# A change to a kernel

A Trainium2 kernel in Tile. Each change is traced through the code before it is run; then its result is given, and at the end why.

## The inputs

The reference program's inputs, by name, type and shape:

~~~text
x: float32 [8, 64, 256]
ctx_1024: float32 [8, 1024, 256]
L0_xattn_cos: float32 [1024, 32]
L0_xattn_sin: float32 [1024, 32]
L0_xattn_ln_lat_g: float32 [256]
L0_xattn_ln_lat_b: float32 [256]
L0_xattn_ln_ctx_g: float32 [256]
L0_xattn_ln_ctx_b: float32 [256]
L0_xattn_Wq: float32 [256, 1024]
L0_xattn_Wkv: float32 [256, 2048]
L0_xattn_Wo: float32 [1024, 256]
L0_xattn_bo: float32 [256]
L0_attn_Wqk: float32 [256, 512]
L0_attn_bqk: float32 [512]
L0_attn_Wgate: float32 [256, 16]
L0_attn_bgate: float32 [16]
L0_attn_Wproj: float32 [256, 256]
L0_attn_bproj: float32 [256]
L0_ffn_gate_w: float32 [256, 8]
L0_ffn_w1: float32 [8, 256, 512]
L0_ffn_b1: float32 [8, 512]
L0_ffn_ln1_g: float32 [8, 512]
L0_ffn_ln1_b: float32 [8, 512]
L0_ffn_w2: float32 [8, 512, 256]
L0_ffn_b2: float32 [8, 256]
L0_ffn_ln_g: float32 [256]
L0_ffn_ln_b: float32 [256]
L1_xattn_Wq: float32 [256, 256]
L1_xattn_bq: float32 [256]
L1_xattn_Wk: float32 [256, 256]
L1_xattn_bk: float32 [256]
L1_xattn_Wv: float32 [256, 256]
L1_xattn_bv: float32 [256]
L1_xattn_Wo: float32 [256, 256]
L1_xattn_bo: float32 [256]
L1_attn_lmlg: float32 [256]
L1_attn_theta: float32 [256]
L1_attn_last_conv_init: float32 [256]
L1_attn_ln_w: float32 [256]
L1_attn_ln_b: float32 [256]
L1_attn_w1: float32 [256, 1024]
L1_attn_b1: float32 [1024]
L1_attn_w2: float32 [1024, 256]
L1_attn_b2: float32 [256]
L1_ffn_W1: float32 [8, 256, 1024]
L1_ffn_b1: float32 [8, 1024]
L1_ffn_W2: float32 [8, 1024, 256]
L1_ffn_b2: float32 [8, 256]
L1_ffn_gate_W: float32 [256, 8]
L1_ffn_shared_W: float32 [256, 256]
L1_ffn_shared_b: float32 [256]
L1_ffn_gamma: float32 [256]
L1_ffn_beta: float32 [256]
~~~

## The kernel

This version passes the check below. Parts that the changes do not touch are left out, as marked.

~~~python
from contextlib import ExitStack
import numpy as np
import concourse.bass as bass
import concourse.tile as tile
from concourse import mybir
from concourse.masks import make_identity
F32 = mybir.dt.float32
FR = mybir.dt.float32r
H = mybir.dt.float16
I32 = mybir.dt.int32
U32 = mybir.dt.uint32
AF = mybir.ActivationFunctionType
ALU = mybir.AluOpType
AX = mybir.AxisListType
PS = bass.MemoryType.PSUM
B, N, D, S = 8, 64, 256, 1024
NT = 4
EPS = 1e-5
E11 = float(np.float32(np.exp(11.0)))
EM11 = float(np.float32(np.exp(-11.0)))
_PP = {}
_ncol = 0
# ... lines 23 to 28 left out
NPP = _ncol
_RR = {n: i for i, n in enumerate(("x0_bo", "a0_bkn", "a0_bp", "f0_g2", "f0_b2", "x1_bo", "a1_b2",
                                   "f1_sb", "f1_gam", "f1_bet"))}
NRR = len(_RR)
class K:
    def __init__(self, ctx, tc, a):
        self.ctx, self.tc, self.nc, self.a = ctx, tc, tc.nc, a
        self.uid = 0
        self.rrt = {}
        self.stop = None
    def pool(self, name, bufs, stack=None, space=None, side=None):
        kw = {} if space is None else {"space": space}
        if space is not bass.MemoryType.DRAM:
            kw["reuse_waits"] = "tile"
        return (stack or self.ctx).enter_context(self.tc.tile_pool(name=name, bufs=bufs, side=side, **kw))
    def t(self, pool, shape, dt, tag, bufs=None):
        self.uid += 1
        return pool.tile(shape, dt, tag=tag, name=f"{tag}_{self.uid}", bufs=bufs)
    def mm3(self, out, pairs, first=True, last=True):
        nc = self.nc
        n = len(pairs)
        for i, ((ah, al), (bh, bl)) in enumerate(pairs):
            nc.tensor.matmul(out, ah, bh, start=(first and i == 0), stop=False)
            nc.tensor.matmul(out, ah, bl, start=False, stop=False)
            nc.tensor.matmul(out, al, bh, start=False, stop=(last and i == n - 1))
    def rsqrt(self, pool, y, var, k):
        v = self.nc.vector
        w = self.t(pool, [128, 4, k], F32, f"rsq{k}")
        ve, vh, t = w[:, 0], w[:, 1], w[:, 2]
        v.tensor_scalar(ve, var, EPS, None, ALU.add)
        v.tensor_scalar(t.bitcast(I32), ve.bitcast(I32), 1, None, ALU.arith_shift_right)
        v.tensor_scalar(y.bitcast(I32), t.bitcast(I32), -1.0, float(0x5F3759DF), ALU.mult, ALU.add)
        v.tensor_scalar(vh, ve, -0.5, None, ALU.mult)
        for _ in range(3):
            v.tensor_tensor(t, y, y, ALU.mult)
            v.tensor_tensor(t, t, vh, ALU.mult)
            v.scalar_tensor_tensor(y, t, 1.5, y, ALU.add, ALU.mult)
    def ln(self, pool, out, x, dim=D):
        v = self.nc.vector
        st = self.t(pool, [128, 6], F32, "lnst")
        mv = self.t(pool, [128, 2], F32, "lnmv")
        r = self.t(pool, [128, 1], F32, "lnr")
        v.bn_stats(st, x)
        v.bn_aggr(mv, st)
        self.rsqrt(pool, r, mv[:, 1:2], 1)
        v.tensor_scalar(out, x, mv[:, 0:1], r, ALU.subtract, ALU.mult)
    def ln4(self, pool, outs, xs):
        v = self.nc.vector
        n = len(xs)
        st = self.t(pool, [128, n, 6], F32, "l4st")
        mv = self.t(pool, [128, n, 2], F32, "l4mv")
        r = self.t(pool, [128, n], F32, "l4r")
        for i in range(n):
            v.bn_stats(st[:, i], xs[i])
            v.bn_aggr(mv[:, i], st[:, i])
        self.rsqrt(pool, r, mv[:, :, 1], n)
        for i in range(n):
            v.tensor_scalar(outs[i], xs[i], mv[:, i, 0:1], r[:, i:i + 1], ALU.subtract, ALU.mult)
    def pp(self, name, i=0, w=1):
        o = _PP[name][0] + i
        return self.ppt[:, o:o + w]
    def load_rr(self, pool, *names, tag=None):
        for i, n in enumerate(names):
            self.rrt[n] = self.t(pool, [128, 256], F32, f"{tag}{i}" if tag else "rr_" + n)
            self.nc.scalar.dma_start(self.rrt[n], self.a["rr"][_RR[n]].partition_broadcast(128))
    def rr(self, name):
        return self.rrt[name]
    def run(self):
        nc, tc, a = self.nc, self.tc, self.a
        cp = self.cp = self.pool("const", 1)
        self.ident = cp.tile([128, 128], F32, name="ident")
        make_identity(nc, self.ident)
        self.identh = cp.tile([128, 128], H, name="identh")
        nc.vector.tensor_copy(self.identh, self.ident)
        self.ppt = cp.tile([128, NPP], F32, name="ppt")
# ... lines 104 to 107 left out
        for t in range(NT):
            nc.sync.dma_start(a["out"][t * 128:(t + 1) * 128, :], x[t])
    def tpose_split(self, psp, tag, nat, hi, lo, col, scale=None, bias=None, tmp=None, ftag="tps_f"):
        nc = self.nc
        ps = self.t(psp, [128, 2, 128], F32, tag)
# ... lines 113 to 124 left out
    def phase1(self):
        nc, tc, a = self.nc, self.tc, self.a
        v = nc.vector
        st = ExitStack()
        c1 = self.pool("p1c", 1, st)
        w1 = self.pool("p1w", 2, st)
        dr = self.pool("p1d", 1, st, bass.MemoryType.DRAM)
# ... lines 132 to 135 left out
        cosT = c1.tile([128, S], F32, name="cosT")
        sinT = c1.tile([128, S], F32, name="sinT")
        wkh = c1.tile([128, 4, 2, 256], FR, name="wkh")
        wkl = c1.tile([128, 4, 2, 256], FR, name="wkl")
        wvh = c1.tile([128, 2, 1024], H, name="wvh")
        wvl = c1.tile([128, 2, 1024], H, name="wvl")
        woh = c1.tile([128, 8, 256], H, name="woh")
        wol = c1.tile([128, 8, 256], H, name="wol")
        betak = c1.tile([128, 8], F32, name="betak")
        betav = c1.tile([128, 8], F32, name="betav")
        g32 = c1.tile([128, 2], F32, name="g32")
        XNh = [c1.tile([128, 258], FR, name=f"XNh{i}") for i in range(16)]
        XNl = [c1.tile([128, 256], FR, name=f"XNl{i}") for i in range(16)]
        qd = [dr.tile([B, 128, 2, 256], H, name=f"qd{g}") for g in range(4)]
        raws = {}
        def load_ctx(b):
            raw = self.t(c1, [128, 8, 256], F32, "raw")
            src = a["ctx"][b].rearrange("(c p) d -> p c d", p=128)
            for i in range(2):
                nc.sync.dma_start(raw[:, 4 * i:4 * i + 4], src[:, 4 * i:4 * i + 4])
            raws[b] = raw
        def load_w(src):
            r = self.t(w1, [128, 2, 256], F32, "sr")
            nc.scalar.dma_start(r, src)
            return r
        def load_wk(g):
            return load_w(a["x0_wk"][:, g * 256:(g + 1) * 256].rearrange("(k p) f -> p k f", p=128))
# ... lines 163 to 189 left out
        def prep_norm(b, c, mv, r):
            raw = raws[b]
            i = (b * 8 + c) % 16
            v.tensor_scalar(raw[:, c], raw[:, c], mv[:, c, 0:1], r[:, c:c + 1], ALU.subtract, ALU.mult)
        def prep_xn(b, c):
            raw = raws[b]
            i = (b * 8 + c) % 16
            nc.scalar.copy(XNh[i][:, 0:256], raw[:, c])
            nc.gpsimd.tensor_tensor(XNl[i], raw[:, c], XNh[i][:, 0:256].bitcast(F32), ALU.subtract)
        CTs = {}
        def prep_tp(b, hf, k):
            raw = raws[b]
            if k == 0:
                CTs[b, hf] = (self.t(w1, [128, 2, 512], FR, "cth", bufs=3), self.t(w1, [128, 2, 512], FR, "ctl", bufs=3))
            th, tl = CTs[b, hf]
            ps = self.t(pm, [128, 512], F32, "m")
            for c in range(4):
                nc.tensor.transpose(ps[:, c * 128:(c + 1) * 128], raw[:, hf * 4 + c, k * 128:(k + 1) * 128], self.ident)
            nc.scalar.copy(th[:, k], ps)
            v.tensor_tensor(tl[:, k], ps, th[:, k].bitcast(F32), ALU.subtract)
# ... lines 210 to 233 left out
        def kfin(u, hf):
            c0, t1 = kst.pop((u, hf))
            sl = slice(hf * 512, hf * 512 + 512)
            rs = self.t(w1, [128, 4, 512], H, "rs")
            nc.scalar.copy(rs[:, 0], c0)
            nc.scalar.copy(rs[:, 1], t1)
            nc.gpsimd.tensor_tensor(rs[:, 2], c0, rs[:, 0], ALU.subtract)
            nc.gpsimd.tensor_tensor(rs[:, 3], t1, rs[:, 1], ALU.subtract)
            for h in range(4):
                nc.sync.dma_start(KSs[u][:, h, sl], rs[h * 32:(h + 1) * 32])
        Qu = {}
        def load_q(u):
            b, g = units[u]
            Qu[u] = self.t(w1, [128, 2, 4, 64], H, "qu", bufs=3)
            nc.sync.dma_start(Qu[u].rearrange("p a h n -> p a (h n)"), qd[g][b])
        Ps = {}
        def qk(s):
            u, c2 = s // 4, s % 4
            KS, Q = KSs[u], Qu[u]
# ... lines 253 to 262 left out
        def psplit(s):
            e = Ps[s]
            ph = self.t(w1, [128, 2, 2, 128], FR, "ph", bufs=4)
            pl = self.t(w1, [128, 2, 2, 128], FR, "pl", bufs=4)
            nc.scalar.copy(ph, e)
            v.tensor_tensor(pl, e, ph.bitcast(F32), ALU.subtract)
            Ps[s] = (ph, pl)
        Os = {}
        def av(s):
            u, c2 = s // 4, s % 4
            b, g = units[u]
            if c2 == 0:
                Os[u] = [self.t(po, [128, 258], F32, f"o{pp}") for pp in range(2)]
            O = Os[u]
            ph, pl = Ps.pop(s)
            for cc in range(2):
                c = c2 * 2 + cc
                i = (b * 8 + c) % 16
                for pp in range(2):
                    nc.tensor.matmul(O[pp], ph[:, cc, pp], XNh[i], start=(c == 0), stop=False)
                    nc.tensor.matmul(O[pp][:, 0:256], ph[:, cc, pp], XNl[i], start=False, stop=False)
                    nc.tensor.matmul(O[pp], pl[:, cc, pp], XNh[i], start=False, stop=(c == 7))
        tails = {}
        def tail_a(u):
            O = Os.pop(u)
            on2 = self.t(w1, [128, 2, 256], F32, "on2")
            for pp in range(2):
                rd = self.t(w1, [128, 1], F32, "rd")
                v.reciprocal(rd, O[pp][:, 256:257])
                nc.scalar.activation(on2[:, pp], O[pp][:, 0:256], AF.Copy, scale=rd)
            tails[u] = on2
        def tail_b(u):
            on2 = tails[u]
            ps = self.t(pm, [128, 2, 2, 128], F32, "m")
            for pp in range(2):
                for k in range(2):
                    nc.tensor.transpose(ps[:, k, pp], on2[:, pp, k * 128:(k + 1) * 128], self.ident)
            oh = self.t(w1, [128, 2, 2, 128], H, "oh", bufs=1)
            ol = self.t(w1, [128, 2, 2, 128], H, "ol", bufs=1)
            nc.scalar.copy(oh, ps)
            v.tensor_tensor(ol, ps, oh, ALU.subtract)
            tails[u] = (oh, ol)
# ... lines 305 to 323 left out
        def beta(dst, j0, w):
            bp = self.t(pm, [128, 256], F32, "m")
            for k in range(2):
                nc.tensor.matmul(bp, brep[:, k], w[:, k], start=(k == 0), stop=(k == 1))
            d = self.t(w1, [128, 2, 128], F32, "e")
            v.tensor_tensor(d, bp.rearrange("p (a b) -> p a b", a=2), self.ident.unsqueeze(1).broadcast_to([128, 2, 128]), ALU.mult)
            v.tensor_reduce(dst[:, j0:j0 + 2], d, AX.X, ALU.add)
        def wk_split(g):
            w = wkr.pop(g)
            for k in range(2):
                nc.scalar.activation(wkh[:, g, k], w[:, k], AF.Copy, scale=self.pp("ctx_g", k))
                v.scalar_tensor_tensor(wkl[:, g, k], w[:, k], self.pp("ctx_g", k), wkh[:, g, k].bitcast(F32), ALU.mult, ALU.subtract)
            beta(betak, g * 2, w)
# ... lines 337 to 369 left out
        def queries(g):
            stg = self.t(w1, [128, B, 2, 4, 64], H, "KS", bufs=3)
            for h in range(4):
                wr = self.t(w1, [128, 2, 128], F32, "wqr")
                c0 = (g * 4 + h) * 128
                nc.sync.dma_start(wr, a["x0_wq"][:, c0:c0 + 128].rearrange("(k p) f -> p k f", p=128))
                wh = self.t(w1, [128, 2, 128], FR, "wqh")
                wl = self.t(w1, [128, 2, 128], FR, "wql")
                nc.scalar.copy(wh, wr)
                nc.gpsimd.tensor_tensor(wl, wr, wh.bitcast(F32), ALU.subtract)
                q = self.t(pk, [128, 8, 64], F32, "k")
                self.mm3(q, [((wh[:, k], wl[:, k]), (lth[:, k, :], ltl[:, k, :])) for k in range(2)])
                nc.scalar.copy(stg[:, :, 0, h], q)
                v.tensor_tensor(stg[:, :, 1, h], q, stg[:, :, 0, h], ALU.subtract)
            nc.sync.dma_start(qd[g].rearrange("b p a x -> p b (a x)"), stg.rearrange("p b a h n -> p b (a h n)"))
# ... lines 385 to 397 left out
        xb = []
# ... lines 399 to 403 left out
        def wv_split(q):
            wr = load_w(a["x0_wv"][:, q * 256:(q + 1) * 256].rearrange("(k p) f -> p k f", p=128))
            for k in range(2):
                o = slice(q * 256, q * 256 + 256)
                nc.scalar.activation(wvh[:, k, o], wr[:, k], AF.Copy, scale=g32[:, k:k + 1])
                v.scalar_tensor_tensor(wvl[:, k, o], wr[:, k], g32[:, k:k + 1], wvh[:, k, o], ALU.mult, ALU.subtract)
            beta(betav, q * 2, wr)
        def wo_split(q):
            wr = load_w(a["x0_wo"][q * 256:(q + 1) * 256, :].rearrange("(j p) f -> p j f", p=128))
            o = slice(q * 2, q * 2 + 2)
            nc.scalar.activation(woh[:, o], wr, AF.Copy, scale=64.0)
            v.scalar_tensor_tensor(wol[:, o], wr, 64.0, woh[:, o], ALU.mult, ALU.subtract)
# ... lines 416 to 419 left out
        NU = len(units)
# ... lines 421 to 480 left out
        return out
    def x0_out(self, pm, ot, woh, wol, xb, out):
        t = len(out)
        ps = self.t(pm, [128, 256], F32, "m")
        self.mm3(ps, [((ot[0][:, j], ot[1][:, j]), (woh[:, j], wol[:, j])) for j in range(8)])
        xt = self.t(self.xp, [128, 256], F32, f"x{t}")
        self.nc.vector.scalar_tensor_tensor(xt, ps, 1.0 / 64, xb[t], ALU.mult, ALU.add)
        out.append(xt)
# ... lines 489 to 549 left out
    def view(hl, off, a, b):
        return tuple(x[:, off:off + a * b].rearrange("p (a b) -> p a b", a=a) for x in hl)
    def small_split(self, pool, tag, shape, src, tmp=None, ttag=None):
        nc = self.nc
        raw = self.t(tmp or pool, shape, F32, ttag or tag + "r")
        nc.sync.dma_start(raw, src)
        hl = self.t(pool, [shape[0], 2] + list(shape[1:]), FR, tag)
        hi, lo = hl[:, 0], hl[:, 1]
        nc.scalar.copy(hi, raw)
        nc.gpsimd.tensor_tensor(lo, raw, hi.bitcast(F32), ALU.subtract)
        return hi, lo
    @staticmethod
    def drain(*gs):
        for g in gs:
            for _ in g:
                pass
    def phase2(self, x):
        nc, tc, a = self.nc, self.tc, self.a
        iota = self.cp.tile([128, 8], F32, name="iota8")
        nc.gpsimd.iota(iota, [[1, 8]], base=0, channel_multiplier=0, allow_small_or_imprecise_dtypes=True)
        self.iota8 = iota
        nstop = 9 if self.stop is None else int(self.stop)
        with ExitStack() as st:
            self.pA = self.pool("ps_A", 2, st, PS)
            self.ph = self.pool("ps_h", 2, st, PS)
            self.sm = self.pool("small", 2, st)
            self.R = self.pool("ring", 2, st)
            self.dr = self.pool("p2d", 1, st, bass.MemoryType.DRAM)
            skv = ExitStack()
            self.kvp = self.pool("kvp", 1, skv, side="right")
            self.kv_init()
            with ExitStack() as sa:
                self.pmm = self.pool("ps_mm", 2, sa, PS)
                if nstop >= 1:
                    with ExitStack() as s2:
                        x = self.attn0(x, s2)
                for b in range(self.KV0):
                    self.drain(self.kv(b))
                if nstop >= 2:
                    with ExitStack() as s2:
                        x = self.moe0(x, s2)
            if nstop >= 3:
                self.pmm = self.pool("ps_po", 1, st, PS)
                self.pops = self.pool("ps_ops", 1, st, PS)
                self.a1_init(st)
                x1 = Xattn1(self, st)
                xa, xb = [], []
                kvs = (p for b in range(self.KV0, B) for p in self.kv(b))
                for s, _ in enumerate(x1.run(x)):
                    for _ in range(self.KVR):
                        next(kvs, None)
                    if s == 0:
                        a1g = self.a1_half(x1.out, 0, (self.ph, "h"), (self.pops, "ops"), xa)
                    if nstop > 3 and len(x1.out) >= 2:
                        for _ in range(self.A1R):
                            next(a1g, None)
# ... lines 606 to 613 left out
                with tc.high_priority():
                    self.drain(self.a1_half(x1.out, 1, (self.pA, "A"), (self.pmm, "mm"), xb))
                    if nstop == 4:
                        return xa + xb
                for e in range(self.NB, self.NA):
                    self.drain(m1.job(e, (0,)))
                with tc.high_priority():
                    m1.pre(1, xb, self.pA, "A")
                for e in range(self.NA, 8):
                    self.drain(m1.job(e, (0, 1)))
                m1.post(0)
                for e in range(self.NA):
                    self.drain(m1.job(e, (1,)))
                m1.post(1)
                return [m1.out[t] for t in range(NT)]
            skv.close()
        return x
    KV0, KVR, NB, NA, A1R = 4, 2, 2, 4, 2
    def kv_init(self):
        a, c = self.a, self.kvp
        self.kvw = (self.small_split(c, "x1wk", [128, 2, 256], a["x1_wk"].rearrange("(k p) f -> p k f", p=128), c, "kk"),
                    self.small_split(c, "x1wv", [128, 2, 256], a["x1_wv"].rearrange("(k p) f -> p k f", p=128), c, "kk"))
        self.kd = [self.dr.tile([2, 3, 16, 8, S], H, name=f"kd{b}") for b in range(B)]
        self.vd = [self.dr.tile([2, 128, 8, 4 * 65], H, name=f"vd{b}") for b in range(B)]
    def kv(self, b):
        nc, a, w = self.nc, self.a, self.kvp
        wk, wv = self.kvw
        src = a["ctx"][b].rearrange("(c p) d -> p c d", p=128)
        for hf in range(2):
            raw = self.t(w, [128, 4, 256], F32, "raw", bufs=2)
            nc.sync.dma_start(raw, src[:, 4 * hf:4 * hf + 4])
            VS = self.t(w, [128, 4, 8, 65], H, "VS")
            nc.gpsimd.memset(VS[:, :, :, 32:33], 1.0)
            kk = self.t(w, [128, 2, 2, 512], H, "kk")
            th = self.t(w, [128, 2, 512], FR, "cth")
            tl = self.t(w, [128, 2, 512], FR, "ctl")
            for k in range(2):
                ps = self.t(self.ph, [128, 512], F32, "h")
                for cc in range(4):
                    nc.tensor.transpose(ps[:, cc * 128:(cc + 1) * 128], raw[:, cc, k * 128:(k + 1) * 128], self.ident)
                nc.scalar.copy(th[:, k], ps)
                nc.vector.tensor_tensor(tl[:, k], ps, th[:, k].bitcast(F32), ALU.subtract)
                yield
            for p in range(2):
                ps = self.t(self.ph, [128, 512], F32, "h")
                pc = slice(p * 128, p * 128 + 128)
                self.mm3(ps, [((wk[0][:, k, pc], wk[1][:, k, pc]), (th[:, k], tl[:, k])) for k in range(2)])
                nc.scalar.activation(kk[:, p, 0], ps, AF.Identity, bias=self.pp("x1_bk", p))
                nc.vector.scalar_tensor_tensor(kk[:, p, 1], ps, self.pp("x1_bk", p), kk[:, p, 0], ALU.add, ALU.subtract)
                yield
            for c2 in range(2):
                ps = self.t(self.ph, [128, 2, 256], F32, "h")
                for cc in range(2):
                    ss = slice((c2 * 2 + cc) * 128, (c2 * 2 + cc) * 128 + 128)
                    self.mm3(ps[:, cc], [((th[:, k, ss], tl[:, k, ss]), (wv[0][:, k], wv[1][:, k])) for k in range(2)])
                cb = slice(c2 * 2, c2 * 2 + 2)
                pv = ps.rearrange("p c (a b) -> p c a b", a=8)
                nc.scalar.copy(VS[:, cb, :, 0:32], pv)
                nc.vector.tensor_tensor(VS[:, cb, :, 33:65], pv, VS[:, cb, :, 0:32], ALU.subtract)
                yield
            sl = slice(hf * 512, hf * 512 + 512)
            for p in range(2):
                for j in range(3):
                    nc.sync.dma_start(self.kd[b][p, j][:, :, sl].rearrange("d q s -> q d s"), kk[:, p, j // 2])
            for q in range(2):
                nc.sync.dma_start(self.vd[b][q][:, 4 * hf:4 * hf + 4], VS[:, :, q * 4:q * 4 + 4].rearrange("p a b c -> p a (b c)"))
    def attn0(self, x, st):
        nc, a = self.nc, self.a
        w = self.pool("a0w", 2, st)
        c = self.pool("a0c", 1, st)
        W = lambda n: a[n].rearrange("(k p) f -> p k f", p=128)
        wq = self.view(self.wload(W("a0_wq")), 0, 2, 512)
        wk = self.view(self.wload(W("a0_wk")), 0, 2, 512)
        wnp = self.wload([W("a0_wn"), W("a0_wp")])
        wn, wp = self.view(wnp, 0, 2, 256), self.view(wnp, 512, 2, 256)
        self.load_rr(c, "a0_bkn", "a0_bp")
        wg = self.small_split(c, "a0wg", [128, 2, 16], W("a0_wg"))
        bg = c.tile([128, 16], F32, name="a0bg")
        nc.sync.dma_start(bg, a["a0_bg"].partition_broadcast(128))
        mask = c.tile([128, 16, 64], F32, name="a0mask")
        nc.sync.dma_start(mask, a["a0_mask"])
        par = c.tile([128, 256], F32, name="a0par")
        nc.sync.dma_start(par, a["a0_par"])
        zh = c.tile([128, 2, 512], FR, name="a0zh")
        zl = c.tile([128, 2, 512], FR, name="a0zl")
# ... lines 699 to 702 left out
        qs = c.tile([128, 4, 512], H, name="a0qs")
        kh = c.tile([128, 4, 512], H, name="a0kh")
        kl = c.tile([128, 4, 512], H, name="a0kl")
# ... lines 706 to 801 left out
    def moe0(self, x, st):
# ... lines 803 to 808 left out
        bt = c.tile([8, 256], F32, name="f0bt")
        nc.sync.dma_start(bt, a["f0_b2"])
        b1r = c.tile([16, 512], F32, name="f0b1r")
        nc.sync.dma_start(b1r, a["f0_b1"])
        selr = c.tile([16, 8, 128], F32, name="f0selr")
        nc.sync.dma_start(selr, a["f0_sel"])
        b1h = c.tile([16, 512], FR, name="f0b1h")
        b1s = c.tile([16, 512], FR, name="f0b1s")
        sel = c.tile([16, 8, 128], FR, name="f0sel")
# ... lines 818 to 820 left out
        zh = c.tile([128, 2, 512], FR, name="f0zh")
        zl = c.tile([128, 2, 512], FR, name="f0zl")
# ... lines 823 to 898 left out
    def filt(self, c):
        nc = self.nc
        v = nc.vector
        ga = self.t(c, [128, 2], F32, "fga")
        nc.scalar.activation(ga, self.pp("lmlg", 0, 2), AF.Exp)
        nc.scalar.activation(ga, ga, AF.Exp, scale=-1.0)
        cs = self.t(c, [128, 2, 2], F32, "fcs")
        kk = self.t(c, [128, 2, 2], F32, "fkk")
        MAGIC = 12582912.0
        v.tensor_scalar(cs[:, 0], self.pp("theta", 0, 2), float(np.pi / 2), None, ALU.add)
        v.tensor_copy(cs[:, 1], self.pp("theta", 0, 2))
        v.tensor_scalar(kk, cs, float(1 / (2 * np.pi)), MAGIC, ALU.mult, ALU.add)
        v.tensor_scalar(kk, kk, -MAGIC, None, ALU.add)
        c1 = float(np.float32(6.28125))
        c2 = float(2 * np.pi - 6.28125)
        v.scalar_tensor_tensor(cs, kk, -c1, cs, ALU.mult, ALU.add)
        v.scalar_tensor_tensor(cs, kk, -c2, cs, ALU.mult, ALU.add)
        v.tensor_scalar(cs, cs, 3.1415925, -3.1415925, ALU.min, ALU.max)
        nc.scalar.activation(cs, cs, AF.Sin)
        v.tensor_tensor(cs[:, 0], cs[:, 0], ga, ALU.mult)
        v.tensor_tensor(cs[:, 1], cs[:, 1], ga, ALU.mult)
        re = self.t(c, [128, 9, 2], F32, "fre")
        im = self.t(c, [128, 9, 2], F32, "fim")
        tt = self.t(c, [128, 2], F32, "ftt")
        v.memset(re[:, 0], 1.0)
        v.memset(im[:, 0], 0.0)
        for n in range(8):
            v.tensor_tensor(re[:, n + 1], re[:, n], cs[:, 0], ALU.mult)
            v.tensor_tensor(tt, im[:, n], cs[:, 1], ALU.mult)
            v.tensor_tensor(re[:, n + 1], re[:, n + 1], tt, ALU.subtract)
            v.tensor_tensor(im[:, n + 1], re[:, n], cs[:, 1], ALU.mult)
            v.tensor_tensor(tt, im[:, n], cs[:, 0], ALU.mult)
            v.tensor_tensor(im[:, n + 1], im[:, n + 1], tt, ALU.add)
        past = self.t(c, [128, 2, 8], F32, "fpa")
        for k in range(2):
            v.tensor_scalar(past[:, k], re[:, 1:9, k], self.pp("last", k), None, ALU.mult)
        return re, past
    def a1_init(self, st):
        nc, a = self.nc, self.a
        c = self.a1c = self.pool("a1c", 1, st)
        self.a1w = self.pool("a1w", 2, st)
        self.load_rr(c, "a1_b2")
        self.a1f = self.filt(c)
        self.hb1 = c.tile([128, 8], F32, name="hb1")
        nc.vector.tensor_scalar(self.hb1, self.pp("a1_b1", 0, 8), 0.5, None, ALU.mult)
        self.a1hT = c.tile([128, 2, 512], F32, name="a1hT")
    def a1_half(self, x, hf, tmp, acc, out):
        nc, a = self.nc, self.a
        v = nc.vector
        w, c = self.a1w, self.a1c
        pt, tt = tmp
        re, past = self.a1f
        hT = self.a1hT
        cv = self.t(w, [128, 2, 256], F32, "cv", bufs=1)
        T = (2 * hf, 2 * hf + 1)
# ... lines 954 to 956 left out
        st = self.t(w, [128, 2, 6], F32, "st")
# ... lines 958 to 1009 left out
        for fc in range(8):
# ... lines 1011 to 1024 left out
            for t in range(2):
                ts = slice(t * 128, t * 128 + 128)
                self.mm3(ops[:, t], [((gh[:, ts], gl[:, ts]), (w2[0][:, f4], w2[1][:, f4]))],
                         first=(fc == 0 and t == 0), last=(fc == 7 and t == 1))
            yield
        for i, t in enumerate(T):
            xb = self.t(w, [128, 256], F32, "xb")
            nc.gpsimd.tensor_tensor(xb, x[t], self.rr("a1_b2"), ALU.add)
            nc.gpsimd.tensor_tensor(xb, xb, x1s[i], ALU.add)
            xt = self.t(self.xp, [128, 256], F32, f"x{t}")
            v.tensor_tensor(xt, ops[:, i], xb, ALU.add)
            out.append(xt)
class Xattn1:
    LEAD = 10
    NK = 8
    HV, LV = (1, 5), (3, 7)
    def __init__(self, K, st):
        self.K = K
        nc, a = K.nc, K.a
        self.w = w = K.pool("x1w", 2, st)
        c = K.pool("x1c", 1, st)
        K.load_rr(c, "x1_bo")
        self.lns = c.tile([128, 1], F32, name="lns")
        nc.gpsimd.memset(self.lns, float(np.log(256.0)))
        self.KS = [c.tile([128, 2, S], H, name=f"x1KS{i}") for i in range(self.NK)]
        self.QB = [c.tile([128, 8, 2, 64], H, name=f"x1QB{i}") for i in range(3)]
        self.ML = c.tile([128, 8, 128], H, name="x1ML")
        nc.gpsimd.memset(self.ML, 0.0)
        for i in range(3):
            nc.gpsimd.memset(self.QB[i], 0.0)
        for i in range(self.NK):
            for p in range(2):
                nc.scalar.dma_start(self.KS[i][p * 64 + 48:p * 64 + 64].rearrange("p a b -> p (a b)"), a["x1_ext"][:, :2 * S])
        self.wo = K.small_split(c, "x1wo", [128, 2, 256], a["x1_wo"].rearrange("(k p) f -> p k f", p=128), w, "p")
        self.QS = [c.tile([128, 8, 256], H, name=f"x1QS{i}") for i in range(2)]
        self.VSs, self.nms, self.Ps, self.POs, self.ot = {}, {}, {}, {}, {}
        self.out = []
    def load(self, s):
        K = self.K
        b, pr = s // 8, s % 8
        T = self.KS[s // 2 % self.NK]
        for p in range(2):
            K.nc.sync.dma_start(T[p * 64:p * 64 + 48], K.kd[b][p][:, :, pr:pr + 2].rearrange("j d q s -> (j d) q s"))
    def loadv(self, q):
        K = self.K
        VS = self.VSs[q] = K.t(self.w, [128, 8, 4, 65], H, "VS")
        K.nc.sync.dma_start(VS.rearrange("p a b c -> p a (b c)"), K.vd[q // 2][q % 2])
    def ks(self, s):
        return self.KS[s // 2 % self.NK][:, s % 2]
    def queries(self, hf, x):
        K, w = self.K, self.w
        nc, a = K.nc, K.a
        v = nc.vector
        zh = K.t(w, [128, 2, 256], FR, "ph")
        zl = K.t(w, [128, 2, 256], FR, "pl")
        z2 = K.t(w, [128, 2, 256], F32, "p")
        wqs = [K.view(K.wload(a["x1_wq"][:, p4 * 512:(p4 + 1) * 512].rearrange("(k p) f -> p k f", p=128)), 0, 2, 512) for p4 in range(2)]
        K.ln4(w, [z2[:, 0], z2[:, 1]], [x[2 * hf], x[2 * hf + 1]])
        for t in range(2):
            K.tpose_split(K.pA, "A", z2[:, t], zh, zl, t * 128)
        yield
        QS = self.QS[hf]
        for p4 in range(2):
            wq = wqs[p4]
            for q2 in range(2):
                ps = K.t(K.pA, [128, 2, 512], F32, "A")
                for i in range(2):
                    q = q2 * 2 + i
                    pr = p4 * 4 + q
                    qc = slice(q * 128, q * 128 + 128)
                    K.mm3(ps[:, i, 0:256], [((wq[0][:, k, qc], wq[1][:, k, qc]), (zh[:, k], zl[:, k])) for k in range(2)])
                    f = K.t(w, [128, 256], F32, "qf", bufs=1)
                    nc.scalar.activation(f, ps[:, i, 0:256], AF.Identity, bias=K.pp("x1_bq", pr))
                    hh = K.t(w, [128, 256], H, "qh")
                    v.tensor_copy(hh, f)
                    v.scalar_tensor_tensor(QS[:, pr], hh, K.pp("m4"), f, ALU.mult, ALU.add)
                yield
    def qkmax(self, s):
        K, v = self.K, self.K.nc.vector
        b, pr = s // 8, s % 8
        QB = self.QB[b % 3]
        if pr == 0:
            for p in range(2):
                r = slice(p * 64, p * 64 + 64)
                v.tensor_copy(QB[r, :, p], self.QS[b // 4][r, :, (b % 4) * 64:(b % 4) * 64 + 64])
            self.nms[b] = K.t(self.w, [128, 8], F32, "nm")
        ps = K.t(K.pA, [128, 1024], F32, "A")
        for hf in range(2):
            hs = slice(hf * 512, (hf + 1) * 512)
            K.nc.tensor.matmul(ps[:, hs], QB[:, pr].rearrange("p a b -> p (a b)"), self.ks(s)[:, hs], start=True, stop=True)
        v.tensor_reduce(self.nms[b][:, pr:pr + 1], ps, AX.X, ALU.max, negate=True)
    def setmax(self, b):
        v = self.K.nc.vector
        ml, nm = self.ML, self.nms.pop(b)
        for p in range(2):
            r = slice(p * 64, p * 64 + 64)
            v.tensor_copy(ml[r, :, p * 64 + 48], nm[r])
            v.tensor_tensor(ml[r, :, p * 64 + 49], nm[r], ml[r, :, p * 64 + 48], ALU.subtract)
    def setmax2(self, b):
        K, v = self.K, self.K.nc.vector
        for h in range(2):
            mt = K.t(K.ph, [128, 4, 128], F32, "h")
            for pr in range(4):
                K.nc.tensor.matmul(mt[:, pr], self.ML[:, h * 4 + pr], K.identh, start=True, stop=True)
            for p in range(2):
                r = slice(p * 64 + 32, p * 64 + 64)
                q = self.QB[b % 3][r, h * 4:h * 4 + 4, p]
                v.tensor_tensor(q, mt[r, :, p * 64:(p + 1) * 64], q, ALU.add)
    def probs(self, s):
        K = self.K
        b, pr = s // 8, s % 8
        sc = K.t(K.pA, [128, 8, 128], F32, "A")
        for cc in range(8):
            K.nc.tensor.matmul(sc[:, cc], self.ks(s)[:, cc * 128:(cc + 1) * 128],
                               self.QB[b % 3][:, pr].rearrange("p a b -> p (a b)"), start=True, stop=True)
        P = K.t(self.w, [128, 8, 128], F32, "p")
        K.nc.scalar.activation(P, sc, AF.Exp, scale=0.25, bias=self.lns)
        self.Ps[s] = P
    def split(self, s):
        K, nc = self.K, self.K.nc
        pr, P = s % 8, self.Ps[s]
        ph = K.t(self.w, [128, 8, 128], H, "ph")
        pl = K.t(self.w, [128, 8, 128], H, "pl")
        if pr in self.HV:
            nc.vector.tensor_copy(ph, P)
        else:
            nc.scalar.copy(ph, P)
        (nc.vector if pr in self.LV else nc.gpsimd).tensor_tensor(pl, P, ph, ALU.subtract)
        self.Ps[s] = (ph, pl)
    def av(self, s):
        K, nc = self.K, self.K.nc
        b, pr = s // 8, s % 8
        if pr == 0:
            self.POs[b] = K.t(K.pmm, [128, 8, 33], F32, "mm")
        po = self.POs[b][:, pr]
        ph, pl = self.Ps.pop(s)
        VS = self.VSs[s // 4][:, :, s % 4]
        for cc in range(8):
            nc.tensor.matmul(po, ph[:, cc], VS[:, cc, 0:33], start=(cc == 0), stop=False)
            nc.tensor.matmul(po[:, 0:32], ph[:, cc], VS[:, cc, 33:65], start=False, stop=False)
            nc.tensor.matmul(po, pl[:, cc], VS[:, cc, 0:33], start=False, stop=(cc == 7))
    def project(self, b):
        K, v = self.K, self.K.nc.vector
        po = self.POs.pop(b)
        on = self.ot["on"] = K.t(self.w, [128, 8, 16], F32, "on")
        rd = K.t(self.w, [128, 8], F32, "rd")
        v.reciprocal(rd, po[:, :, 32])
        for p in range(2):
            r = slice(p * 64, p * 64 + 64)
            v.tensor_tensor(on[r], po[r, :, p * 16:(p + 1) * 16], rd[r].unsqueeze(2).broadcast_to([64, 8, 16]), ALU.mult)
    def project1(self, b):
        K, v, ot = self.K, self.K.nc.vector, self.ot
        on = ot["on"]
        if b % 2 == 0:
            ot[0] = (K.t(self.w, [128, 2, 128], FR, "oth"), K.t(self.w, [128, 2, 128], FR, "otl"))
        oth, otl = ot[0]
        ps = K.t(K.ph, [128, 2, 64], F32, "h")
        K.nc.tensor.transpose(ps.rearrange("p a b -> p (a b)"), on.rearrange("p a b -> p (a b)"), K.ident)
        h2 = slice((b % 2) * 64, (b % 2) * 64 + 64)
        of = K.t(self.w, [128, 2, 64], F32, "of", bufs=1)
        for p in range(2):
            v.tensor_scalar(of[:, p], ps[:, p], K.pp("x1_bv", p), None, ALU.add)
        v.tensor_copy(oth[:, :, h2], of)
        v.tensor_tensor(otl[:, :, h2], of, oth[:, :, h2].bitcast(F32), ALU.subtract)
        if b % 2 == 1:
            ot[1] = (b // 2, oth, otl)
    def project2(self, x):
        K, v = self.K, self.K.nc.vector
        t, oth, otl = self.ot.pop(1)
        pj = K.t(K.ph, [128, 256], F32, "h")
        K.mm3(pj, [((oth[:, k], otl[:, k]), (self.wo[0][:, k], self.wo[1][:, k])) for k in range(2)])
        xb = K.t(self.w, [128, 256], F32, "xb")
        K.nc.gpsimd.tensor_tensor(xb, x[t], K.rr("x1_bo"), ALU.add)
        xt = K.t(K.xp, [128, 256], F32, f"x{t}")
        v.tensor_tensor(xt, pj, xb, ALU.add)
        self.out.append(xt)
    def run(self, x):
        L = self.LEAD
        for s in range(0, L + 5, 2):
            self.load(s)
        yield from self.queries(0, x)
        q1 = self.queries(1, x)
        for s in range(-L, 64 + 6):
            n = s + L + 5
            if 0 <= s and n < 64 and n % 2 == 0:
                self.load(n)
            if -2 <= s < 62 and s % 4 == 2:
                self.loadv((s + 2) // 4)
            m = s + L
            if m < 64:
                self.qkmax(m)
                if m % 8 == 7:
                    self.setmax(m // 8)
            if 0 <= s + 1 < 64:
                self.probs(s + 1)
            if 0 <= s < 64:
                self.split(s)
            if m % 8 == 0 and 0 < m <= 64:
                self.setmax2(m // 8 - 1)
            if 0 <= s - 1 < 64:
                self.av(s - 1)
                if (s - 1) % 8 == 7:
                    self.project((s - 1) // 8)
            if s >= 10 and s % 8 == 2:
                self.project1((s - 10) // 8)
            if 1 in self.ot and s % 8 == 4:
                self.project2(x)
            if s >= 4:
                next(q1, None)
            yield
class Moe1:
    def __init__(self, K, st):
        self.K = K
        self.w = K.pool("f1w", 2, st, side="right")
        a, c = K.a, K.pool("f1c", 1, st, side="right")
        self.c = c
        K.load_rr(c, "f1_gam", "f1_bet", "f1_sb", tag="rr")
        self.gw = K.small_split(c, "f1gw", [128, 2, 8], a["f1_gw"].rearrange("(k p) f -> p k f", p=128))
        self.sw = K.small_split(c, "c4", [128, 2, 256], a["f1_sw"].rearrange("(k p) f -> p k f", p=128), self.w, "gf")
        self.bt = c.tile([8, 256], F32, name="f1bt")
        K.nc.sync.dma_start(self.bt, a["f1_b2"])
        self.zh, self.zl, self.comb, self.acc, self.xs, self.out = {}, {}, {}, {}, {}, {}
    def pre(self, hf, xs, pool, tag):
        K, w = self.K, self.w
# ... lines 1249 to 1251 left out
        T = (2 * hf, 2 * hf + 1)
# ... lines 1253 to 1263 left out
        ps = K.t(pool, [128, 2, 256], F32, tag)
# ... lines 1265 to 1276 left out
    def job(self, e, halves):
        K, w = self.K, self.w
        nc, v, a = K.nc, K.nc.vector, K.a
        OP = ((K.pops, "ops"), (K.pmm, "mm"))
        ops = {hf: K.t(OP[hf][0], [128, 2, 256], F32, OP[hf][1]) for hf in halves}
        n = 256 * len(halves)
        for hh in range(2):
# ... lines 1284 to 1303 left out
        for hf in halves:
# ... lines 1305 to 1307 left out
    def post(self, hf):
        K, w = self.K, self.w
        v = K.nc.vector
        T = (2 * hf, 2 * hf + 1)
        ys = [K.t(w, [128, 256], F32, "z", bufs=4) for _ in T]
        K.ln4(w, ys, [self.acc[t] for t in T])
# ... lines 1314 to 1320 left out
def _layout(i):
# ... lines 1322 to 1325 left out
    o["cosT"] = np.tile(f("L0_xattn_cos").T, (4, 1))
    o["sinT"] = np.tile(f("L0_xattn_sin").T, (4, 1))
# ... lines 1328 to 1340 left out
    bqk = f("L0_attn_bqk")
    ii, jj = np.arange(64)[:, None], np.arange(64)[None, :]
    win = np.array([max(4, 256 // 2 ** h) for h in range(16)])
    ok = (jj <= ii)[None] & (jj > ii - win[:, None, None])
    m = np.where(ok, 0.0, -1e30).astype(np.float32).transpose(1, 0, 2)[:, ho]
    o["a0_mask"] = np.concatenate([m, m], axis=0)
    par = np.zeros((2, 64, 8, 2, 16), np.float32)
    for h in range(2):
        par[h, :, :, h] = 1.0
    o["a0_par"] = par.reshape(128, 256)
    o["f0_gw"], o["f0_w1"], o["f0_b1"] = f("L0_ffn_gate_w"), f("L0_ffn_w1"), np.repeat(f("L0_ffn_b1"), 2, axis=0)
    o["f0_w2"], o["f0_b2"] = f("L0_ffn_w2"), f("L0_ffn_b2")
    o["f0_sel"] = np.repeat(np.repeat(np.eye(8, dtype=np.float32), 2, axis=0)[:, :, None], 128, axis=2)
    eo = lambda m: m.reshape(m.shape[:-1] + (8, 2, 16)).swapaxes(-3, -2).reshape(m.shape)
    o["x1_wk"] = eo(f("L1_xattn_Wk").T)
    o["x1_wv"] = f("L1_xattn_Wv").T
    o["x1_wo"] = np.ascontiguousarray(eo(f("L1_xattn_Wo")).T)
    def qst(m):
        m = m.reshape(m.shape[:-1] + (16, 16))
        return np.stack([m, m, m, np.zeros_like(m)], axis=-2).reshape(m.shape[:-2] + (1024,))
    o["x1_wq"] = qst(f("L1_xattn_Wq").T)
    ext = np.zeros((16, 8 * S), np.float16)
    ext[:2] = 1.0
    o["x1_ext"] = ext
    o["a1_w1"], o["a1_w2"] = f("L1_attn_w1"), f("L1_attn_w2")
    o["f1_gw"], o["f1_w1"], o["f1_w2"] = f("L1_ffn_gate_W"), f("L1_ffn_W1"), f("L1_ffn_W2")
    o["f1_sw"], o["f1_b2"] = f("L1_ffn_shared_W"), f("L1_ffn_b2")
    p = np.arange(128)
    cols = lambda v, n: v.reshape(n, 128).T
    pp = dict(
        lat_g=cols(f("L0_xattn_ln_lat_g"), 2), lat_b=cols(f("L0_xattn_ln_lat_b"), 2),
        ctx_g=cols(f("L0_xattn_ln_ctx_g"), 2), ctx_b=cols(f("L0_xattn_ln_ctx_b"), 2),
        a0_bq=cols(dup(bqk[:256]), 4), a0_bk=cols(dup(bqk[256:]), 4),
        f0_g=cols(f("L0_ffn_ln1_g").reshape(-1), 32), f0_b=cols(f("L0_ffn_ln1_b").reshape(-1), 32),
        x1_bq=cols(qst(f("L1_xattn_bq")), 8), x1_bk=cols(eo(f("L1_xattn_bk")), 2), x1_bv=cols(eo(f("L1_xattn_bv")), 2),
        lmlg=cols(f("L1_attn_lmlg"), 2), theta=cols(f("L1_attn_theta"), 2), last=cols(f("L1_attn_last_conv_init"), 2),
        ln_w=cols(f("L1_attn_ln_w"), 2), ln_b=cols(f("L1_attn_ln_b"), 2), a1_b1=cols(f("L1_attn_b1"), 8),
        f1_b1=cols(f("L1_ffn_b1").reshape(-1), 64),
        m32=-((p % 32) >= 16).astype(np.float32)[:, None], m4=-((p % 64) // 16 == 1).astype(np.float32)[:, None], odd=-(p % 2).astype(np.float32)[:, None])
    o["pp"] = np.concatenate([pp[n] for n in _PP], axis=1)
    rr = dict(x0_bo=f("L0_xattn_bo"), a0_bkn=hd(bqk[256:]), a0_bp=f("L0_attn_bproj"), f0_g2=f("L0_ffn_ln_g"),
              f0_b2=f("L0_ffn_ln_b"), x1_bo=f("L1_xattn_bo"), a1_b2=f("L1_attn_b2"), f1_sb=f("L1_ffn_shared_b"),
              f1_gam=f("L1_ffn_gamma"), f1_bet=f("L1_ffn_beta"))
    o["rr"] = np.stack([rr[n] for n in _RR])
    return {k: np.ascontiguousarray(v) for k, v in o.items()}
def kernel(**inputs):
    import concourse.bacc as _bacc
# ... lines 1388 to 1390 left out
    for n, arr in _layout(inputs).items():
        arrays[f"in_{n}"] = arr
        aps[n] = nc.dram_tensor(f"in_{n}", arr.shape, mybir.dt.from_np(arr.dtype), kind="ExternalInput").ap()
    aps["out"] = nc.dram_tensor("out_0", (512, 256), F32, kind="ExternalOutput").ap()
# ... lines 1395 to 1400 left out
~~~

## The check

Each version is built for the chip and then run in the instruction-level simulator with its race detector on. The run must end, and the outputs must be finite and agree with the reference within bounds. A version can fail by a data race, a semaphore race, a deadlock, NaN or inf, wrong values, a read of memory that it has not written, or a refusal by the build. The simulator fills memory that was never written with NaN and refuses most reads of bytes that still belong to an earlier tile. Tile gives a tile its slot at its first write; tiles of one tag take their slots in the order in which the code first writes them, while other ready work may be reordered; a deadlock over slots is found when the kernel is built. The race detector takes semaphore waits and drains, with what follows from them, as order. Queue order serves between TensorE's matmuls and transposes, except in the row-tile case below; on another engine it does not order a compute instruction's write after an earlier compute instruction's read, whatever the distance. It also counts as data races, when nothing orders them, two engines on one PSUM bank and 32-partition quadrant, reads included; two matmuls from different row tiles of one tiling mode into one bank and quadrant; and two Pool instructions in which different Q7 cores both read or both write the same 16 partitions, the cores being counted from each operand's start partition. A wait on an engine's compute instruction covers its earlier compute instructions. Most reads of SBUF or PSUM bytes last written under another tensor's name are refused, padding included.

## Change 1, to the kernel above

~~~diff
--- before.py
+++ after.py
@@ -575,14 +575,20 @@
             self.sm = self.pool("small", 2, st)
             self.R = self.pool("ring", 2, st)
             self.dr = self.pool("p2d", 1, st, bass.MemoryType.DRAM)
+            self.ec = self.pool("early", 1, st)
             skv = ExitStack()
             self.kvp = self.pool("kvp", 1, skv, side="right")
             self.kv_init()
+            self.load_rr(self.ec, "x1_bo", "a1_b2")
+            self.lns = self.ec.tile([128, 1], F32, name="lns")
+            nc.gpsimd.memset(self.lns, float(np.log(256.0)))
             with ExitStack() as sa:
                 self.pmm = self.pool("ps_mm", 2, sa, PS)
                 if nstop >= 1:
                     with ExitStack() as s2:
                         x = self.attn0(x, s2)
+                self.x1wo = self.small_split(self.ec, "x1wo", [128, 2, 256], a["x1_wo"].rearrange("(k p) f -> p k f", p=128), self.kvp, "kk")
+                self.a1f = self.filt(self.ec)
                 for b in range(self.KV0):
                     self.drain(self.kv(b))
                 if nstop >= 2:
@@ -630,10 +636,12 @@
         return x
     KV0, KVR, NB, NA, A1R = 4, 2, 2, 4, 2
     def kv_init(self):
-        a, c = self.a, self.kvp
+        nc, a, c = self.nc, self.a, self.kvp
         self.kvw = (self.small_split(c, "x1wk", [128, 2, 256], a["x1_wk"].rearrange("(k p) f -> p k f", p=128), c, "kk"),
                     self.small_split(c, "x1wv", [128, 2, 256], a["x1_wv"].rearrange("(k p) f -> p k f", p=128), c, "kk"))
-        self.kd = [self.dr.tile([2, 3, 16, 8, S], H, name=f"kd{b}") for b in range(B)]
+        self.kd = [self.dr.tile([128, 8, S], H, name=f"kd{b}") for b in range(B)]
+        for b in range(B):
+            nc.sync.dma_start(self.kd[b].rearrange("(p r) q s -> p r (q s)", p=2)[:, 48:64], a["x1_ext"])
         self.vd = [self.dr.tile([2, 128, 8, 4 * 65], H, name=f"vd{b}") for b in range(B)]
     def kv(self, b):
         nc, a, w = self.nc, self.a, self.kvp
@@ -674,7 +682,8 @@
             sl = slice(hf * 512, hf * 512 + 512)
             for p in range(2):
                 for j in range(3):
-                    nc.sync.dma_start(self.kd[b][p, j][:, :, sl].rearrange("d q s -> q d s"), kk[:, p, j // 2])
+                    r0 = p * 64 + j * 16
+                    nc.sync.dma_start(self.kd[b][r0:r0 + 16, :, sl].rearrange("d q s -> q d s"), kk[:, p, j // 2])
             for q in range(2):
                 nc.sync.dma_start(self.vd[b][q][:, 4 * hf:4 * hf + 4], VS[:, :, q * 4:q * 4 + 4].rearrange("p a b c -> p a (b c)"))
     def attn0(self, x, st):
@@ -937,8 +946,6 @@
         nc, a = self.nc, self.a
         c = self.a1c = self.pool("a1c", 1, st)
         self.a1w = self.pool("a1w", 2, st)
-        self.load_rr(c, "a1_b2")
-        self.a1f = self.filt(c)
         self.hb1 = c.tile([128, 8], F32, name="hb1")
         nc.vector.tensor_scalar(self.hb1, self.pp("a1_b1", 0, 8), 0.5, None, ALU.mult)
         self.a1hT = c.tile([128, 2, 512], F32, name="a1hT")
@@ -1043,19 +1050,12 @@
         nc, a = K.nc, K.a
         self.w = w = K.pool("x1w", 2, st)
         c = K.pool("x1c", 1, st)
-        K.load_rr(c, "x1_bo")
-        self.lns = c.tile([128, 1], F32, name="lns")
-        nc.gpsimd.memset(self.lns, float(np.log(256.0)))
         self.KS = [c.tile([128, 2, S], H, name=f"x1KS{i}") for i in range(self.NK)]
         self.QB = [c.tile([128, 8, 2, 64], H, name=f"x1QB{i}") for i in range(3)]
         self.ML = c.tile([128, 8, 128], H, name="x1ML")
         nc.gpsimd.memset(self.ML, 0.0)
         for i in range(3):
             nc.gpsimd.memset(self.QB[i], 0.0)
-        for i in range(self.NK):
-            for p in range(2):
-                nc.scalar.dma_start(self.KS[i][p * 64 + 48:p * 64 + 64].rearrange("p a b -> p (a b)"), a["x1_ext"][:, :2 * S])
-        self.wo = K.small_split(c, "x1wo", [128, 2, 256], a["x1_wo"].rearrange("(k p) f -> p k f", p=128), w, "p")
         self.QS = [c.tile([128, 8, 256], H, name=f"x1QS{i}") for i in range(2)]
         self.VSs, self.nms, self.Ps, self.POs, self.ot = {}, {}, {}, {}, {}
         self.out = []
@@ -1063,8 +1063,7 @@
         K = self.K
         b, pr = s // 8, s % 8
         T = self.KS[s // 2 % self.NK]
-        for p in range(2):
-            K.nc.sync.dma_start(T[p * 64:p * 64 + 48], K.kd[b][p][:, :, pr:pr + 2].rearrange("j d q s -> (j d) q s"))
+        K.nc.sync.dma_start(T, K.kd[b][:, pr:pr + 2])
     def loadv(self, q):
         K = self.K
         VS = self.VSs[q] = K.t(self.w, [128, 8, 4, 65], H, "VS")
@@ -1088,16 +1087,16 @@
             wq = wqs[p4]
             for q2 in range(2):
                 ps = K.t(K.pA, [128, 2, 512], F32, "A")
+                f = K.t(w, [128, 2, 256], F32, "p" if hf == 0 else "qf", bufs=2 - hf)
+                pr = p4 * 4 + q2 * 2
                 for i in range(2):
                     q = q2 * 2 + i
-                    pr = p4 * 4 + q
                     qc = slice(q * 128, q * 128 + 128)
                     K.mm3(ps[:, i, 0:256], [((wq[0][:, k, qc], wq[1][:, k, qc]), (zh[:, k], zl[:, k])) for k in range(2)])
-                    f = K.t(w, [128, 256], F32, "qf", bufs=1)
-                    nc.scalar.activation(f, ps[:, i, 0:256], AF.Identity, bias=K.pp("x1_bq", pr))
-                    hh = K.t(w, [128, 256], H, "qh")
-                    v.tensor_copy(hh, f)
-                    v.scalar_tensor_tensor(QS[:, pr], hh, K.pp("m4"), f, ALU.mult, ALU.add)
+                    nc.scalar.activation(f[:, i], ps[:, i, 0:256], AF.Identity, bias=K.pp("x1_bq", pr + i))
+                hh = K.t(w, [128, 2, 256], H, "qh", bufs=1)
+                v.tensor_copy(hh, f)
+                v.scalar_tensor_tensor(QS[:, pr:pr + 2], hh, K.pp("m4"), f, ALU.mult, ALU.add)
                 yield
     def qkmax(self, s):
         K, v = self.K, self.K.nc.vector
@@ -1138,7 +1137,7 @@
             K.nc.tensor.matmul(sc[:, cc], self.ks(s)[:, cc * 128:(cc + 1) * 128],
                                self.QB[b % 3][:, pr].rearrange("p a b -> p (a b)"), start=True, stop=True)
         P = K.t(self.w, [128, 8, 128], F32, "p")
-        K.nc.scalar.activation(P, sc, AF.Exp, scale=0.25, bias=self.lns)
+        K.nc.scalar.activation(P, sc, AF.Exp, scale=0.25, bias=K.lns)
         self.Ps[s] = P
     def split(self, s):
         K, nc = self.K, self.K.nc
@@ -1192,8 +1191,8 @@
         K, v = self.K, self.K.nc.vector
         t, oth, otl = self.ot.pop(1)
         pj = K.t(K.ph, [128, 256], F32, "h")
-        K.mm3(pj, [((oth[:, k], otl[:, k]), (self.wo[0][:, k], self.wo[1][:, k])) for k in range(2)])
-        xb = K.t(self.w, [128, 256], F32, "xb")
+        K.mm3(pj, [((oth[:, k], otl[:, k]), (K.x1wo[0][:, k], K.x1wo[1][:, k])) for k in range(2)])
+        xb = K.t(self.w, [128, 256], F32, "xb", bufs=1)
         K.nc.gpsimd.tensor_tensor(xb, x[t], K.rr("x1_bo"), ALU.add)
         xt = K.t(K.xp, [128, 256], F32, f"x{t}")
         v.tensor_tensor(xt, pj, xb, ALU.add)
@@ -1204,23 +1203,25 @@
             self.load(s)
         yield from self.queries(0, x)
         q1 = self.queries(1, x)
-        for s in range(-L, 64 + 6):
+        m, pend = 0, []
+        for s in range(-2, 64 + 6):
             n = s + L + 5
             if 0 <= s and n < 64 and n % 2 == 0:
                 self.load(n)
             if -2 <= s < 62 and s % 4 == 2:
                 self.loadv((s + 2) // 4)
-            m = s + L
-            if m < 64:
+            while m < min(64, 8 if s < -1 else s + L, 10 + 3 * (s + 1) // 2):
                 self.qkmax(m)
-                if m % 8 == 7:
-                    self.setmax(m // 8)
+                m += 1
+                if m % 8 == 0:
+                    self.setmax(m // 8 - 1)
+                    pend.append((s + 1 if s >= 0 else s, m // 8 - 1))
             if 0 <= s + 1 < 64:
                 self.probs(s + 1)
             if 0 <= s < 64:
                 self.split(s)
-            if m % 8 == 0 and 0 < m <= 64:
-                self.setmax2(m // 8 - 1)
+            if pend and pend[0][0] <= s:
+                self.setmax2(pend.pop(0)[1])
             if 0 <= s - 1 < 64:
                 self.av(s - 1)
                 if (s - 1) % 8 == 7:
@@ -1359,8 +1360,8 @@
         m = m.reshape(m.shape[:-1] + (16, 16))
         return np.stack([m, m, m, np.zeros_like(m)], axis=-2).reshape(m.shape[:-2] + (1024,))
     o["x1_wq"] = qst(f("L1_xattn_Wq").T)
-    ext = np.zeros((16, 8 * S), np.float16)
-    ext[:2] = 1.0
+    ext = np.zeros((2, 16, 8 * S), np.float16)
+    ext[:, :2] = 1.0
     o["x1_ext"] = ext
     o["a1_w1"], o["a1_w2"] = f("L1_attn_w1"), f("L1_attn_w2")
     o["f1_gw"], o["f1_w1"], o["f1_w2"] = f("L1_ffn_gate_W"), f("L1_ffn_W1"), f("L1_ffn_W2")
~~~

### Trace

1. Hunks in order.
- `phase2`: new pool "early" (`bufs` 1), opened before the right-side `kvp`. It takes `rr_x1_bo`, `rr_a1_b2`, `lns`, `x1wo` (raw staged under `kvp` tag "kk") and the `filt` tiles.
- `kv_init`: `kd[b]` becomes `[128, 8, S]`, and a new DRAM-to-DRAM DMA fills rows 48:64 of each half from `x1_ext`.
- `kv`: stores go to rows `r0:r0+16`.
- `a1_init` and `Xattn1.__init__`: the moved loads and the `KS` extension DMAs are removed.
- `load`: one DMA of 128 partitions.
- `queries`: `f` is `[128,2,256]` with tag "p" (`bufs=2`) for hf 0 and "qf" (`bufs=1`) for hf 1; "qh" is doubled with `bufs=1`.
- `probs` uses `K.lns`; `project2` uses `K.x1wo`, and "xb" gets `bufs=1`.
- `run`: a new `qkmax`/`setmax`/`setmax2` schedule through `m` and `pend`.
- `_layout`: `ext` becomes `(2, 16, 8*S)`.

2. Is every row of `kd[b]` written before `load` reads it? `r0 = p*64 + j*16` gives 0, 16, 32, 64, 80, 96, so rows 0:48 and 64:112 are covered, both `sl` halves. The new DMA writes `"(p r) q s -> p r (q s)"` `[:, 48:64]`, shape [2,16,8192], rows 48:64 and 112:128, equal to the shape of `ext`. All 128 rows are written under the name `kd{b}`. The old index `[p, j, d]` landed on partition `p*64 + j*16 + d`, the same row as now. Ones sit in rows 48, 49, 112, 113 for every q. Both sides are float16, so the sync queue needs no cast, and runs of 8192 elements keep descriptors few. `load` copies [128,2,S] into `T` [128,2,S].

3. Is `kd[b]` complete in program order? `load(n)` is unchanged in position (`n = s + 15`, s ≥ 0), and the loop starting at −2 removes no load. The `kvs` stepping depends on the yield count. Each `kv` yields 2×6 = 12 times, and its last stores are emitted at call 13. Before trip s there are 5 yields from `queries(0)` plus s+2 trips, each followed by 2 calls: 2(s+7) calls. `kv(4)` ends at call 13, `kv(5)` at 25, `kv(6)` at 37, `kv(7)` at 49, the call that finds the generator exhausted.
- b=4: first load n=32 at s=17, 48 calls done, 13 needed.
- b=5: n=40 at s=25, 64 calls.
- b=7: n=56 at s=41, 96 calls against 49.
- `loadv(8)` (b=4) comes at s=30. All reads follow their writers.

4. The `m` loop. `3 * (s + 1) // 2` is floor(3(s+1)/2).
- s=−2: min(8, 10−2) = 8. `qkmax(0..7)`, `setmax(0)`, pend (−2, 0); `setmax2(0)` runs in the same trip.
- s=−1: min(9, 10) = 9, `qkmax(8)`; `probs(0)` follows `setmax2(0)`.
- s=0: min(10, 11) = 10. From then the third bound exceeds s+10, so m = s+10 after trip s, and trip s runs `qkmax(s+9)`.
- `setmax(b)` at s = 8b−2, `setmax2(b)` at s = 8b−1, for b = 1..7 (b=7: s=54 and 55).
- All 64 `qkmax` calls and all 8 `setmax2` calls are emitted.

5. Does `probs` for batch b follow `setmax2(b)`? `probs(s + 1)` with s+1 = 8b is emitted at s = 8b−1. In that trip the order is `self.probs(s + 1)`, `self.split(s)`, then `self.setmax2(pend.pop(0)[1])`. For b=1: s=6 gives m=16, pend (7, 1); at the end of s=6, 7 <= 6 is false. At s=7, `probs(8)` is emitted first, then `setmax2(1)`. The old code had `qkmax(15)` at s=5 (m = s+10 inclusive), `setmax2(1)` at s=6 and `probs(8)` at s=7. The exclusive bound `m < s + L` moves everything one trip later. So `probs(8b)` reads `QB[b % 3][:, 0]` before `setmax2(b)` adds into it. Tile tracks that as a read followed by a write and orders it, so no race arises.

6. What does `probs(8b)` read in rows 48, 49? `qkmax` at pr=0 copies `QS` rows into `QB`. `qst` stacks `zeros_like` as the fourth 16-row block of weight and bias, and `m4` is zero outside rows 16:32, so rows 48:64 hold 0. `setmax2` adds −max (high and low parts, via `ML` columns 48, 49) into those rows, which meet the ones of `KS`. Without it, `P = exp(0.25*score + ln 256)` has no max subtracted, for pair 0 of batches 1..7. The bytes are written, so there is no NaN from unwritten memory. `project` divides by the ones column `po[:, :, 32]`, and all 8 chunks share the missing shift, so the softmax cancels it unless something overflows.

7. Does it overflow? `split` copies `P` into `ph` of dtype `H`, float16, whose largest value is 65504. Overflow needs 256·exp(0.25·score) > 65504, so 0.25·score > 5.55. Each affected step holds 128×1024 scores, about 917,000 over seven batches. With inf in `ph`, `pl = P − ph` is −inf, and `av` adds inf and −inf into NaN. The input scale is not in the printed lines. With unit-variance logits, 5.55 sigma over 917,000 samples is about a 1.5 % event; with standard deviation 1.5 it is near certain; with small-scale weights it never occurs. `ctx` enters `kv` unnormalised, the query side passes `ln4`. The kernel spends a whole extra matmul pass on the max and splits it into two float16 parts, which suggests maxima of some size, though this does not prove it.

8. Slots of tag "p" in `queries(0)`: `z2` takes slot 1 of 2 and its last reader is `tpose_split` (body partly left out), before any `f` write. Four `f` tiles rotate; each is read by two vector instructions that follow its two writes. `bufs=2` equals the pool value. "qf" and "qh" with one slot are released by `scalar_tensor_tensor` before the next write, so no cycle forms. `QS[:, pr:pr + 2]`, `hh` and `f` are all [128,2,256] from partition 0. `pr + i` reproduces `p4*4 + q`. ScalarE reads bank i of `ps` while TensorE writes the other bank, and Tile orders same-bank pairs.

9. `QS[1]` is first read by `qkmax(32)` at s=23; `q1` advances from s=4 and finishes its 5 segments by s=8. `KS` slot reuse: `load(n)` at s = n−15 overwrites steps n−16, n−15, whose last `probs` came at s = n−16; Tile's write-after-read edge covers it. `qkmax(s+9)` needs a load emitted at least 5 trips before; loads 0..14 precede the loop. "nm" is popped by `setmax(b)` before `qkmax` of b+1. `QB[b % 3]` is rewritten at s = 8b−9, after `probs` of b−3 ended at s = 8b−18.

10. Moved setup: the "kk" raw for `x1wo` is read by its two splits before `kv(0)` writes `kk`; it is 2048 bytes against 4096. `filt` reads only `ppt`. "xb" with one slot has one tile live. The early pool adds about 2 + 4 + under 1 KiB per partition during `attn0` and `moe0`, whose totals are partly left out, so the sum cannot be formed.

11. Weighing. The certain fault is `probs(8b)` before `setmax2(b)` for b = 1..7; its effect depends on the data: harmless below a logit of 5.55, inf in float16 `ph` above. A space refusal is possible but unshown. The forecast is inf or NaN from `split`, with a pass close behind if logits are small.

Verdict before the run: it produces NaN or inf (chance of passing: 45 in 100).

### Result

The version produced NaN or inf.

~~~text
NonfiniteError: the PE array's copy of I-14068's weights has 507 nonfinite elements, 3.094482421875%
~~~

## Trying a fix

Step 5 found the order and step 7 its effect: 507 of 128×128 weight elements is 3.0945 %, which fits a float16 `ph[:, cc]` in `av`. `qkmax` must regain one trip; raising the bound keeps `setmax` and `setmax2` a trip apart.

~~~diff
--- before.py
+++ after.py
@@ -1211,5 +1211,5 @@
             if -2 <= s < 62 and s % 4 == 2:
                 self.loadv((s + 2) // 4)
-            while m < min(64, 8 if s < -1 else s + L, 10 + 3 * (s + 1) // 2):
+            while m < min(64, 8 if s < -1 else s + L + 1, 10 + 3 * (s + 1) // 2):
                 self.qkmax(m)
                 m += 1
~~~

After trip s from −1 on, m is s+11, so `setmax(b)` falls at 8b−3 and `setmax2(b)` at 8b−2, before `probs(8b)` at 8b−1; batch 0 stays at −2. `qkmax(s+10)` still follows its load by five trips, and `QB` and `QS[1]` are free or ready in time. No tile grows. What remains is a race or wrong value that the nonfinite stop hid; none is visible in the moved setup. Chance of passing: 84 in 100.

The patched version passed the check.

The run confirms that the order closes the nonfinite weights and that nothing else in the change trips the check; the patched version was not run on a chip. The patch cures the fault. It gives up only the one-trip delay of `qkmax` and keeps the burst for batch 0 and the moved setup. Appending `s` in place of `s + 1` to `pend` would also put `setmax2(b)` ahead, in the trip of `setmax(b)`. That was not run, but by the code `qkmax` did not have to regain a trip, as the try said it must.

## Why change 1 failed

The rule comes from the code: `setmax2(b)` must add −max into `QB` before the first `probs` of batch b, because the float16 copy in `split` comes before the division in `project` that would cancel a missing shift. In the original kernel the inclusive `m = s + L` placed `setmax2(b)` one trip ahead of `probs(8b)`, so `P` stayed near 256 at most.

The missing shift would arise on a chip too, since the code fixes the order; what the float16 conversion leaves there was not run.

The trace in hindsight. Step 5 decided it, and steps 6 and 7 carried it to the float16 copy. Step 7 left the input scale open; the message, together with the repair that passed, indicates that the unshifted `P` does pass the float16 limit on these inputs. The NaN from inf plus −inf in `av` is not shown, as the run stopped at the weights. Steps 7 and 11 put the limit slightly too high: ln(65504/256) is about 5.545, not 5.55. Step 8 rested in part on the left-out `tpose_split`, and step 10 on left-out pool totals. The version built and ran, which closes the space and slot doubts. No second fault showed in the patched version.

To carry over. When a software-pipelined schedule is rewritten, as here from `m = s + L` to a `while m < bound` loop, tabulate the trip of each producer and consumer again, including their order inside one trip. Tile keeps a read and a later write of the same bytes in the order in which the code emits them, so a consumer emitted too early reads the old value without any race.
